# A change to a kernel

A Trainium2 kernel in raw Bass. Each change is traced through the code before it is run; then its result is given, and at the end why.

## The inputs

From the reference program:

~~~python
kernel_name = 'mk_sandwich_d2_jaxref_r8_1a3faf'
~~~

The reference program's inputs, by name, type and shape:

~~~text
L0_attn_x: float32 [1, 2048, 128]
L0_attn_WQ: float32 [128, 128]
L0_attn_WK: float32 [128, 128]
L0_attn_WV: float32 [128, 128]
L0_attn_WO: float32 [128, 128]
L0_ffn_fast_b: float32 [16, 16]
L0_ffn_w_fc: float32 [512, 128]
L0_ffn_w_proj: float32 [128, 512]
L0_ffn_u: float32 [512, 16]
L0_ffn_v: float32 [16, 128]
L0_ffn_gate: float32 []
L1_attn_W_in: float32 [512, 128]
L1_attn_conv_w: float32 [256, 1, 4]
L1_attn_conv_b: float32 [256]
L1_attn_W_x: float32 [96, 256]
L1_attn_W_dt: float32 [256, 64]
L1_attn_b_dt: float32 [256]
L1_attn_A_log: float32 [256, 16]
L1_attn_D_param: float32 [256]
L1_attn_W_out: float32 [128, 256]
L1_ffn_W: float32 [128, 128]
L1_ffn_b: float32 [128]
L1_ffn_lora_down: float32 [4, 100]
L1_ffn_lora_up: float32 [50, 4]
L1_ffn_down_aux: float32 [100, 128]
L1_ffn_up_aux: float32 [128, 50]
~~~

## The kernel

This version passes the check below. Parts that the changes do not touch are left out, as marked.

~~~python
from contextlib import ExitStack
import numpy as np
import concourse.bass as bass
from concourse import mybir
ALU = mybir.AluOpType
ACT = mybir.ActivationFunctionType
AX = mybir.AxisListType
F32 = mybir.dt.float32
BF16 = mybir.dt.bfloat16
I32 = mybir.dt.int32
P = 128
S = 2048
D = 128
HEADS, DK = 16, 8
TILES = S // P
CW = 512
# ... lines 17 to 22 left out
DI, NST, DTR, CONV = 256, 16, 64, 4
HALVES = DI // P
# ... lines 25 to 36 left out
GROUPS = DI // CPG
PAIRS = GROUPS // 2
SUBS = 32 // CPG
def build(nc, a):
    ctx = ExitStack()
    with ctx:
        def sb(name, shape, dt=F32):
            return ctx.enter_context(nc.sbuf_tensor(name, shape, dt))
        def sem(name):
            return ctx.enter_context(nc.semaphore(name))
        banks = ctx.enter_context(nc.psum_tensor("bank", [P, 8, CW], F32))
        bank = [banks[:, i, :] for i in range(8)]
        st_bank = bank[0:3]
        pv_ps = bank[7]
# ... lines 51 to 54 left out
        xT = sb("xT", [P, 4 + S])
        xTc = [xT[:, 4 + CW * c:4 + CW * (c + 1)] for c in range(CHUNKS)]
# ... lines 57 to 61 left out
        arena_q = sb("arena_q", [P, 8192])
        arena_k = sb("arena_k", [P, 8192])
        arena_v = sb("arena_v", [P, 8192])
        qs = arena_q[:, 0:4096].bitcast(BF16).rearrange("p (b h t) -> p b h t", b=2, h=8)
        ks = arena_k[:, :].bitcast(BF16).rearrange("p (h t) -> p h t", h=8)
        vaug = arena_v[:, :].rearrange("p (j h e) -> p j h e", j=TILES, h=HEADS)
        parts = sb("parts", [P, 2, 2, 3, CW], BF16)
        probs = sb("probs", [P, 3, 4, CW])
        maxcol = sb("maxcol", [P, 2, TPC, 4, CHUNKS])
        rowmax = sb("rowmax", [P, 2, TPC, 4])
# ... lines 72 to 78 stand in the diff
        attnT = sb("attnT", [P, CW])
        sub = xT[:, 4:].rearrange("p (i e) -> p i e", e=D)
        xc = arena_q[:, 0:4096].rearrange("p (h t) -> p h t", h=2)
        sz = arena_q[:, 4096:8192].rearrange("p (h t) -> p h t", h=2)
        delta = arena_k[:, 0:4096].rearrange("p (h t) -> p h t", h=2)
        dxc = arena_k[:, 4096:8192].rearrange("p (h t) -> p h t", h=2)
        ring = arena_v[:, :].rearrange("p (r t) -> p r t", t=CW)
        NB, NH, NHC = 2, 2, 4
        bu_ring = [ring[:, i:i + 2, :] for i in (0, 2)]
        h_ring = [ring[:, i:i + 2, :] for i in (4, 6)]
        hc_ring = [ring[:, i:i + 2, :] for i in (8, 10, 12, 14)]
# ... lines 90 to 93 left out
        sp_a, sp_b = ring[:, 0:2, :], ring[:, 2:4, :]
        carry = sb("carry", [P, GROUPS])
        relu = probs[:, 0, :, :]
        relu2 = probs[:, 1:3, :, :]
        ident = sb("ident", [P, P])
# ... lines 99 to 109 left out
        w_fc = probs[:, 0, 0, :].rearrange("p (m e) -> p m e", m=HT)
        w_pj = probs[:, 0, 1, :]
# ... lines 112 to 115 left out
        w_in = probs[:, 0, 2, :].rearrange("p (m e) -> p m e", m=4)
        conv_w = sb("conv_w", [P, HALVES, CONV])
        conv_b = sb("conv_b", [P, HALVES])
        w_x = probs[0:96, 0, 3, 0:DI]
# ... lines 120 to 124 left out
        w_out = probs[:, 0, 3, DI:]
        w_l = probs[:, 1, 0, 0:D]
        b_l = sb("b_l", [1, D])
        l_down = sb("l_down", [LR, DDIM])
        l_up = sb("l_up", [UDIM, LR])
        d_aux = probs[0:DDIM, 1, 0, D:2 * D]
        u_aux = probs[:, 1, 0, 2 * D:2 * D + UDIM]
        tern_fc = attn[:, 0, :, :]
        tern_pj = attn[:, 1, :, :].rearrange("p i e -> p (i e)")
        tmp_w = nrm[:, :, :, :].rearrange("p a i e -> p a (i e)")
        scl = sb("scl", [P, 3, HT + 1])
        fcT = sb("fcT", [P, HIDDEN])
        pjT = sb("pjT", [P, HT, D])
# ... lines 138 to 145 stand in the diff
        woutT = sb("woutT", [P, HALVES, D])
        neg_a = sb("neg_a", [P, HALVES, NST])
        neg_ag = sb("neg_ag", [P, GROUPS])
        a_max = sb("a_max", [P, HALVES])
        ldT = probs[0:DDIM, 1, 2, 16:16 + LR]
        luT = probs[0:LR, 1, 2, 32:32 + UDIM]
        uaT = probs[0:UDIM, 1, 2, 2 * D:3 * D]
        r1 = probs[0:LR, 1, 2, 3 * D:4 * D]
        r2 = probs[0:UDIM, 1, 3, 0:D]
        wlT = sb("wlT", [P, D])
        bmax = sb("bmax", [P, CHUNKS, TPC])
        diag = ring[:, 4, :].rearrange("p (i t) -> p i t", i=TPC)
        bnd_a, bnd_b, bnd_h = ring[:, 5:7, :], ring[:, 7:9, :], ring[:, 9:11, :]
        y_a, y_b = probs[:, 0, 0:2, :], probs[:, 0, 2, :]
        d_diag = probs[:, 2, 0, 0:DI].rearrange("p (h e) -> p h e", h=HALVES)
        bnd_c = sb("bnd_c", [P, HALVES])
        bnd_m = sb("bnd_m", [P, CHUNKS])
        over = sb("over", [P, 1])
        over_i = sb("over_i", [1, 1], I32)
        eps_col = sb("eps_col", [P, 1])
        h_last, h_next = sb("h_last", [P, 1]), sb("h_next", [P, 1])
        two_ones = float(np.array([0x3F803F80], np.uint32).view(np.float32)[0])
        def q_bank(c, m):
            return bank[(1 if c % 2 == 0 else 4) + m]
        def prep_bank(n):
            return bank[6 + n % 2]
        dxc_ps = banks[:, 0:2, :]
        y_ps = bank[6]
        tail_ps = bank[7]
        def mamba_bank(c):
            return bank[3] if c else bank[7]
        def bmax_bank(c):
            return bank[1] if c < CHUNKS - 1 else bank[6]
        def decay_bank(m):
            return bank[2 + m % 4]
# ... lines 181 to 187 left out
        wqkv_in, weights_in = sem("wqkv_in"), sem("weights_in")
        N_WEIGHTS = 22
# ... lines 190 to 200 left out
        prep_dve, prep_pe, prep_act = sem("prep_dve"), sem("prep_pe"), sem("prep_act")
        qkv_ps, v_taken, parts_done = sem("qkv_ps"), sem("v_taken"), sem("parts_done")
        hi_done, resid_done, mid_done = sem("hi_done"), sem("resid_done"), sem("mid_done")
        parts_stored = [sem(f"parts_stored{c}") for c in range(CHUNKS)]
        stacked = [sem(f"stacked{c}") for c in range(CHUNKS)]
        pads = sem("pads")
        scores_ps, scores_max = sem("scores_ps"), sem("scores_max")
        max_parts, maxT_ps, maxT_done = sem("max_parts"), sem("maxT_ps"), sem("maxT_done")
        max_rows = [sem(f"max_rows{i}") for i in range(2)]
        sT_ps, exp_done, pv_done, pv_taken = sem("sT_ps"), sem("exp_done"), sem("pv_done"), sem("pv_taken")
        oT_ps, attn_done, attnT_ps, attnT_done = sem("oT_ps"), sem("attn_done"), sem("attnT_ps"), sem("attnT_done")
# ... lines 212 to 217 stand in the diff
        dt_ps, sp_a_done, sp_exp, sp_ln, delta_done, dxc_done = (sem(n) for n in ("dt_ps", "sp_a_done", "sp_exp", "sp_ln", "delta_done", "dxc_done"))
        bt_ps, diag_done, bm_ps, bnd_b_done, bnd_abs, bnd_exp, bnd_done = (sem(n) for n in ("bt_ps", "diag_done", "bm_ps", "bnd_b_done", "bnd_abs", "bnd_exp", "bnd_done"))
        over_done, over_ps, flag_done = sem("over_done"), sem("over_ps"), sem("flag_done")
        delta_ps, dxc_in, decay_done, bu_done, h_done, hc_done, hc_used = (
            sem(n) for n in ("delta_ps", "dxc_in", "decay_done", "bu_done", "h_done", "hc_done", "hc_used"))
        y_done, yout_ps, fin_ps, stored = (sem(n) for n in ("y_done", "yout_ps", "fin_ps", "stored"))
        clip_done, carry_set, carry_done, y_sum, y_clip = (sem(n) for n in ("clip_done", "carry_set", "carry_done", "y_sum", "y_clip"))
        d_ready = sem("d_ready")
        eps_set = sem("eps_set")
# ... lines 227 to 298 left out
        def in_round(k, lag):
            return 0 <= k - lag < CHUNKS
# ... lines 301 to 306 left out
        def _(sp):
# ... lines 308 to 313 left out
            d = lambda dst, src, **k: sp.dma_start(dst, src, **k).then_inc(weights_in, 16)
            d(w_fc[:], a["L0_ffn_w_fc"].rearrange("(m p) e -> p m e", p=P))
            d(w_pj[:], a["L0_ffn_w_proj"])
            d(w_in[:], a["L1_attn_W_in"].rearrange("(m p) e -> p m e", p=P))
            d(conv_w[:], a["L1_attn_conv_w"].rearrange("(h p) o k -> p h (o k)", p=P))
            d(conv_b[:], a["L1_attn_conv_b"].rearrange("(h p) -> p h", p=P), allow_slow_non_contiguous=True)
# ... lines 320 to 377 left out
            for c in range(CHUNKS):
                t = slice(CW * c, CW * (c + 1))
# ... lines 380 to 391 left out
        def _(pool):
# ... lines 393 to 395 left out
            chained(nc.gpsimd.memset(ident[:], 1.0), 1)
            chained(nc.gpsimd.affine_select(out=ident[:], in_=ident[:], compare_op=ALU.is_equal, fill=0.0, base=0,
                                            pattern=[[-1, P]], channel_multiplier=1), 2)
            nc.gpsimd.memset(ones[:], 1.0).then_inc(consts, 1)
            nc.gpsimd.memset(xT[:, 0:4], 0.0).then_inc(consts, 1)
            nc.gpsimd.tensor_copy(ident_b[:], ident[:]).then_inc(consts, 1)
            nc.gpsimd.tensor_scalar(centre[:], ident[:], 1.0 / D, None, ALU.subtract).then_inc(consts, 1)
# ... lines 403 to 431 left out
            for u, (c, quad) in enumerate(unit):
                if c and quad == 0:
                    pool.wait_ge(xn_done[0], CHUNKS)
                    for c2 in ((0,), (1,), (2, 3))[c - 1]:
                        for i in range(TPC * c2, TPC * (c2 + 1)):
                            ins = nc.gpsimd.tensor_scalar(x[:, i, :], x[:, i, :], moments[:, i, 0:1], None, ALU.subtract)
                        ins.then_inc(x_centred, 1)
                for j in range(TPC * c, steps[u]):
                    s_ = step_base[u] + j
                    q0 = P * (j - TPC * c)
                    for m in range(2):
                        pool.wait_ge(exp_done, 4 * s_ + 2 * m + 2)
# ... lines 444 to 450 stand in the diff
                        if k >= 2:
                            pool.wait_ge(pj_ps, k - 1)
                        nc.gpsimd.tensor_tensor(relu2[:, k % 2, m, :], relu[:, m, :], relu[:, m, :],
                                                ALU.mult).then_inc(relu2_done, 1)
            def clip_input(q):
                b = bu_ring[q % NB]
                pool.wait_ge(bu_done, q + 1)
                nc.gpsimd.tensor_scalar(b, b, 10.0, -10.0, ALU.min, ALU.max).then_inc(clip_done, 1)
            pool.wait_ge(weights_in, 16 * N_WEIGHTS)
            pool.wait_ge(pj_ps, CHUNKS)
            for hf in range(HALVES):
                nc.gpsimd.tensor_scalar(d_diag[:, hf, :], ident[:, :], d_par[:, hf:hf + 1], None,
                                        ALU.mult).then_inc(d_ready, 1)
            def gate_y(c, hf):
# ... lines 465 to 469 left out
                nc.gpsimd.tensor_tensor(now, y_a[:, hf, :], now, ALU.mult).then_inc(y_done, 1)
            def add_normed(c, n, done):
                xs = x[:, TPC * c:TPC * (c + 1), :]
                pool.wait_ge(nrm_done, n)
                nc.gpsimd.tensor_tensor(xs, xs, nrm[:, 0, :, :], ALU.add).then_inc(done, 1)
            def weigh_states(q):
                t = slice(CW * (q // PAIRS), CW * (q // PAIRS + 1))
# ... lines 477 to 480 left out
                nc.gpsimd.tensor_tensor(hc_ring[q % NHC], h_ring[q % NH], c_of_t, ALU.mult).then_inc(hc_done, 1)
# ... lines 482 to 499 left out
            for i in range(S // P - TPC, S // P):
                ins = nc.gpsimd.tensor_scalar(x[:, i, :], x[:, i, :], moments[:, i, 0:1], None, ALU.add)
            ins.then_inc(x_uncentred, 1)
        @block.tensor
        def _(pe):
            mm, tr = pe.matmul, pe.transpose
            def transposed_chunk(k, c, src, dst):
                for i in range(TPC):
                    ins = tr(dst[:, P * i:P * (i + 1)], src[:, c % 2, i, :], ident[:, :])
                ins.then_inc(xT_ps[k], 1)
            def qkv(c):
# ... lines 511 to 513 left out
                transposed_chunk(0, c, xn, bank[0])
# ... lines 515 to 521 left out
                mm(q_bank(c, 0), w_qkvo[:, 0, :], xTc[c], start=True, stop=True).then_inc(qkv_ps, 1)
                mm(q_bank(c, 1), w_qkvo[:, 1, :], xTc[c], start=True, stop=True).then_inc(qkv_ps, 1)
                for i in range(TPC):
                    ins = mm(bank[3][:, P * i:P * (i + 1)], xTc[c][:, P * i:P * (i + 1)], w_qkvo[:, 2, :],
# ... lines 526 to 530 left out
            def slot(n):
                if n >= 2:
                    pe.wait_ge(prep_act, n - 1)
                return prep_bank(n)
            pe.wait_ge(weights_in, 16 * N_WEIGHTS)
            b0 = slot(0)
            for m in range(HT):
                ins = tr(b0[0:RANK, P * m:P * (m + 1)], w_u[:, m, :], ident[:, :])
            ins.then_inc(prep_pe, 1)
            b1 = slot(1)
            tr(b1[0:RANK, 0:RANK], fb[:, :], ident[0:RANK, 0:RANK])
            tr(b1[0:DDIM, 32:32 + LR], l_down[:, :], ident[0:LR, 0:LR])
            tr(b1[0:LR, 64:64 + UDIM], l_up[:, :], ident[0:UDIM, 0:UDIM])
            tr(b1[:, 2 * P:2 * P + GROUPS], a_rows[:, :], ident[0:GROUPS, 0:GROUPS])
            mm(b1[0:UDIM, P:2 * P], u_aux[:, :], centre[:, :], start=True, stop=True).then_inc(prep_pe, 1)
            b2 = slot(2)
            for i in range(2):
                tr(b2[:, P * i:P * (i + 1)], w_in[:, 2 + i, :], ident[:, :])
            for i in range(2):
                ins = mm(b2[:, 2 * P + P * i:3 * P + P * i], w_out[:, P * i:P * (i + 1)], centre[:, :], start=False,
                         stop=(i == 1), skip_group_check=True)
            ins.then_inc(prep_pe, 1)
            b3 = slot(3)
            for i in range(2):
                tr(b3[:, P * i:P * i + 96], w_x[:, P * i:P * (i + 1)], ident[0:96, 0:96])
            for i in range(2):
# ... lines 557 to 571 stand in the diff
            for m in range(HT):
                ins = mm(b6[:, P * m:P * (m + 1)], tern_pj[:, P * m:P * (m + 1)], centre[:, :], start=(m == 0),
                         stop=(m == HT - 1), skip_group_check=True)
            ins.then_inc(prep_pe, 1)
            b7 = slot(7)
            mm(b7[0:RANK, 0:D], fbT[:, :], w_v[:, :], start=True, stop=True)
            mm(b7[0:LR, P:2 * P], ldT[:, :], d_aux[:, :], start=True, stop=True,
               skip_group_check=True).then_inc(prep_pe, 1)
            b8 = slot(8)
            pe.wait_ge(prep_act, 8)
            mm(b8[0:UDIM, 0:D], luT[:, :], r1[:, :], start=True, stop=True).then_inc(prep_pe, 1)
            b9 = slot(9)
            pe.wait_ge(prep_dve, 3)
            for m in range(HT):
                mm(b9[:, P * m:P * (m + 1)], tern_fc[:, m, :], ident[:, :], start=(m == 0), stop=False,
                   skip_group_check=True)
                ins = mm(b9[:, P * m:P * (m + 1)], q1[:, :], uT[:, P * m:P * (m + 1)], start=False,
                         stop=(m == HT - 1), skip_group_check=True)
            ins.then_inc(prep_pe, 1)
            b10 = slot(10)
            pe.wait_ge(prep_act, 9)
            mm(b10[:, 0:D], w_l[:, :], centre[:, :], start=True, stop=False)
            mm(b10[:, 0:D], r2[:, :], uaT[:, :], start=False, stop=True).then_inc(prep_pe, 1)
# ... lines 595 to 612 left out
            def scores(v, p):
# ... lines 614 to 622 left out
                for par in range(2):
                    r = HALF * par
                    ins = mm(b[:, par, 0:w], qs[r:r + ROWS, c % 2, 2 * quad + m, P * i:P * (i + 1)],
                             ks[r:r + ROWS, 2 * quad + m, CW * g:CW * g + w], start=True, stop=not on_diag)
                if on_diag:
                    for one, cut in ((ident_b, mask_qk), (ident_s, mask_s)):
                        for par in range(2):
                            r = HALF * par
                            ins = mm(b[:, par, w - P:w], one[r:r + HALF, :], cut[r:r + HALF, :], start=False,
                                     stop=(one is ident_s))
                ins.then_inc(scores_ps, 1)
            def scores_T(u, j, m):
                c, quad = unit[u]
                q0 = CW - queries(c, j)
                for par in range(2):
# ... lines 638 to 641 left out
                    mm(st_bank[g % 3][:, q0:CW], ks[r:r + ROWS + 3, 2 * quad + m, P * j:P * (j + 1)],
                       qs[r:r + ROWS + 3, c % 2, 2 * quad + m, q0:CW], start=True, stop=True).then_inc(sT_ps, 1)
            def weigh(u, j, part):
# ... lines 645 to 655 left out
                for n in range(4):
                    ins = mm(pv_ps[32 * n:32 * n + 32, lo:hi], vaug[:, j, 4 * quad + n, :],
                             probs[:, s % 3, n, lo:hi], start=(j == 0 and part == 0),
# ... lines 659 to 662 left out
            def turn_max(v):
# ... lines 664 to 666 left out
                for i in range(TPC):
                    ins = tr(m16[0:12, P * i:P * (i + 1)], maxparts[:, v % 2, i, :, :].rearrange("p n s -> p (n s)"),
                             ident_b[:, :])
                ins.then_inc(maxT_ps, 1)
            def turn_out(u):
# ... lines 672 to 674 left out
                for i in range(TPC):
                    ins = tr(b[:, 0, P * i:P * (i + 1)], oT[:, u % 2, P * i:P * (i + 1)], ident[:, :])
                ins.then_inc(oT_ps, 1)
            def project_out(c):
# ... lines 679 to 682 left out
                for i in range(TPC):
                    ins = tr(b[:, 0, P * i:P * (i + 1)], attn[:, c % 2, i, :], ident[:, :])
                ins.then_inc(attnT_ps, 1)
                pe.wait_ge(attnT_done, c + 1)
                for i in range(TPC):
                    ins = mm(b[:, 1, P * i:P * (i + 1)], attnT[:, P * i:P * (i + 1)], w_qkvo[:, 3, :],
# ... lines 689 to 719 left out
            def up(c, part=range(HT)):
                pe.wait_ge(xT_done[1], c + 1)
                for m in part:
                    if HT * c + m >= 2:
                        pe.wait_ge(relu_done, HT * c + m - 1)
                    mm(bank[1 + m % 2], fcT[:, P * m:P * (m + 1)], xTc[c], start=True, stop=True).then_inc(fc_ps, 1)
            def down(c):
                pe.wait_ge(relu2_done, HT * (c + 1))
                if c:
                    pe.wait_ge(x2_done, c)
                if c >= 2:
                    pe.wait_ge(xT_done[2], c)
                for i in range(TPC):
                    for m in range(HT):
                        ins = mm(bank[3][:, P * i:P * (i + 1)], relu2[:, c % 2, m, P * i:P * (i + 1)], pjT[:, m, :],
                                 start=(i == 0 and m == 0), stop=(m == HT - 1), skip_group_check=True)
# ... lines 736 to 749 stand in the diff
                mm(bank[6 + hf], zT[:, P * hf:P * (hf + 1)], xTc[c], start=True, stop=True).then_inc(pre_ps, 1)
            def mamba_transpose(c):
                pe.wait_ge(xn_done[2], c + 1)
                if c:
# ... lines 754 to 760 stand in the diff
                             start=(hf == 0), stop=(hf == HALVES - 1))
                ins.then_inc(dtl_ps, 1)
            def dt_projection(c):
                pe.wait_ge(dtl_done, c + 1)
# ... lines 765 to 771 stand in the diff
                ins.then_inc(bt_ps, 1)
            def spread_bmax(c):
                pe.wait_ge(diag_done, c + 1)
                if c < CHUNKS - 1:
                    pe.wait_ge(relu_done, HT * CHUNKS)
                if c:
                    pe.wait_ge(bnd_b_done, 2 * c)
                for i in range(TPC):
                    ins = mm(bmax_bank(c)[:, P * i:P * (i + 1)], ones[:, :], diag[:, i, :], start=(i == 0),
                             stop=(i == TPC - 1), skip_group_check=True)
                ins.then_inc(bm_ps, 1)
            def spread(dst, src, m):
                c, hf, blk, sub = group_of(m)
                rows = slice(32 * blk, 32 * blk + 32)
                return mm(dst, sel[rows, sub, :], src[rows, hf, CW * c:CW * (c + 1)], start=True, stop=True,
# ... lines 787 to 814 left out
            def sum_states(q):
                if q % (PAIRS // HALVES) == 0 and q:
                    pe.wait_ge(y_sum, q // (PAIRS // HALVES))
                if q % (PAIRS // HALVES) == 0:
                    c, hf, _, _ = group_of(2 * q)
                    pe.wait_ge(d_ready, HALVES)
                    mm(y_ps, d_diag[:, hf, :], xc[:, hf, CW * c:CW * (c + 1)], start=True, stop=True)
                pe.wait_ge(hc_done, q + 2)
                for m in range(2 * q, 2 * q + 4):
                    _, _, blk, sub = group_of(m)
                    mm(y_ps[32 * blk:32 * blk + 32, :], gather[:, sub, :], hc_ring[m // 2 % NHC][:, m % 2, :],
                       start=False, stop=(sub == SUBS - 1), tile_position=(0, 32 * blk),
                       skip_group_check=True).then_inc(hc_used, 1)
            def out_projection(c):
                if c:
                    pe.wait_ge(nrm_done, 2 * c)
                for hf in range(HALVES):
                    pe.wait_ge(y_done, 2 * c + hf + 1)
                    for i in range(TPC):
                        t1 = CW * c + P * i
                        ins = mm(tail_ps[:, P * i:P * (i + 1)], sz[:, hf, t1:t1 + P], woutT[:, hf, :],
# ... lines 836 to 840 left out
            def last_linear(c):
                pe.wait_ge(xT_done[3], c + 1)
                mm(tail_ps, ones[0:1, :], b_l[:, :].rearrange("p (a e) -> p a e", a=1).to_broadcast([1, TPC, D]),
                   start=True, stop=True)
                for i in range(TPC):
                    ins = mm(tail_ps[:, P * i:P * (i + 1)], xTc[c][:, P * i:P * (i + 1)], wlT[:, :],
                             start=False, stop=True, skip_group_check=True)
                ins.then_inc(fin_ps, 1)
            for k in range(ROUNDS):
# ... lines 850 to 853 left out
                elif in_round(k, 0):
                    up(k)
                if k == 1:
                    pe.wait_ge(sub_done, CHUNKS)
                if in_round(k + 1, 0):
                    up_transpose(k + 1, bank[0])
                if k == 0:
                    project_out(CHUNKS - 1)
                if k == ROUNDS - 1:
# ... lines 863 to 883 stand in the diff
            pe.wait_ge(flag_done, 1)
            pe.wait_ge(bnd_b_done, 2 * CHUNKS)
            for q in range(Q):
                c, i = divmod(q, PAIRS)
                if q + 1 < Q:
                    spread_both(q + 1)
                if q >= SUM_LAG and q % 2 == 1:
                    sum_states(q - SUM_LAG)
                if c and i == YOUT_AT:
# ... lines 893 to 902 left out
        def _(act):
            f = nc.scalar.activation
            def ln_rstd(k, c):
                t = TILES * k + TPC * c
                act.wait_ge(moments_of[k], c + 1)
                f(lnvar[:, t:t + TPC], moments[:, t:t + TPC, 1], ACT.Ln, bias=eps_col[:, 0:1]).then_inc(lnvar_of[k], 1)
                act.wait_ge(lnvar_of[k], c + 1)
                f(rstd[:, t:t + TPC], lnvar[:, t:t + TPC], ACT.Exp, scale=-0.5).then_inc(rstd_of[k], 1)
            def take_xT(k, c, src):
                act.wait_ge(xT_ps[k], c + 1)
                f(xTc[c], src, ACT.Copy).then_inc(xT_done[k], 1)
# ... lines 914 to 920 left out
            def square_rstd(k, c):
# ... lines 922 to 924 left out
                f(lnvar[:, t:t + TPC], squares[:, n:n + TPC], ACT.Ln, bias=eps_col[:, 0:1],
                  scale=1.0 / D).then_inc(lnvar_of[k], 1)
                act.wait_ge(lnvar_of[k], c + 1)
                f(rstd[:, t:t + TPC], lnvar[:, t:t + TPC], ACT.Exp, scale=-0.5).then_inc(rstd_of[k], 1)
                act.wait_ge(rstd_of[k], c + 1)
            def finish_on_act(c, i):
# ... lines 931 to 933 left out
                if i == NORM5:
# ... lines 935 to 939 left out
                    for t in range(TPC):
                        r = TILES * 5 + TPC * c + t
                        ins = f(nrm[:, 0, t, :], tail_tile(t), ACT.Copy, scale=rstd[:, r:r + 1])
# ... lines 943 to 946 left out
                if i == NORM6:
# ... lines 948 to 950 left out
                    for t in range(TPC):
                        r = TILES * 6 + TPC * c + t
                        ins = f(xn[:, c % 2, t, :], x[:, TPC * c + t, :], ACT.Copy, scale=rstd[:, r:r + 1])
# ... lines 954 to 959 left out
                if i == NORM7:
# ... lines 961 to 964 left out
                    for t in range(TPC):
                        r = TILES * 7 + TPC * c + t
                        ins = f(nrm[:, 0, t, :], tail_tile(t), ACT.Identity, scale=rstd[:, r:r + 1],
                                bias=moments[:, TPC * c + t, 0:1])
# ... lines 969 to 973 left out
            def take_qkv(c):
                take_xT(0, c, bank[0])
                if c >= 2:
                    act.wait_ge(parts_stored[c - 2], 32)
                for m in range(2):
                    act.wait_ge(qkv_ps, 3 * c + m + 1)
                    f(parts[:, c % 2, m, 0, :], q_bank(c, m), ACT.Copy).then_inc(hi_done, 1)
                act.wait_ge(qkv_ps, 3 * c + 3)
                act.wait_ge(consts, 15)
                f(vaug[:, TPC * c:TPC * (c + 1), :, 0:DK],
                  bank[3].rearrange("p (i h d) -> p i h d", i=TPC, h=HEADS), ACT.Copy).then_inc(v_taken, 1)
            def middle_parts(c):
                for m in range(2):
                    act.wait_ge(resid_done, 2 * c + m + 1)
                    f(parts[:, c % 2, m, 1, :], resid[:, m, :], ACT.Copy).then_inc(mid_done, 1)
# ... lines 989 to 991 left out
            def took(ins):
                ins.then_inc(prep_act, 1)
            act.wait_ge(weights_in, 16 * N_WEIGHTS)
            f(neg_a[:, :, :], a_log[:, :, :], ACT.Exp).then_inc(act_step, 1)
            act.wait_ge(prep_pe, 1)
            took(f(uT[:, :], prep_bank(0)[0:RANK, :], ACT.Copy))
            act.wait_ge(prep_pe, 2)
            b1 = prep_bank(1)
            f(fbT[:, :], b1[0:RANK, 0:RANK], ACT.Copy)
            f(neg_ag[:, :], b1[:, 2 * P:2 * P + GROUPS], ACT.Exp)
            f(ldT[:, :], b1[0:DDIM, 32:32 + LR], ACT.Copy)
            f(luT[:, :], b1[0:LR, 64:64 + UDIM], ACT.Copy)
            took(f(uaT[:, :], b1[0:UDIM, P:2 * P], ACT.Copy))
            act.wait_ge(prep_pe, 3)
            b2 = prep_bank(2)
            f(zT[:, :], b2[:, 0:2 * P], ACT.Copy)
            took(f(woutT[:, :, :].rearrange("p h e -> p (h e)"), b2[:, 2 * P:4 * P], ACT.Copy))
            act.wait_ge(prep_pe, 4)
            b3 = prep_bank(3)
            wx_ps = b3[:, 0:2 * P].rearrange("p (h e) -> p h e", h=2)
            f(wxT[:, :, :], wx_ps[:, :, 0:96], ACT.Copy)
# ... lines 1013 to 1021 stand in the diff
            act.wait_ge(prep_pe, 8)
            f(q1[:, :], prep_bank(7)[0:RANK, 0:D], ACT.Copy, scale=gate[0:RANK, 0:1])
            took(f(r1[:, :], prep_bank(7)[0:LR, P:2 * P], ACT.Copy))
            act.wait_ge(prep_pe, 9)
            took(f(r2[:, :], prep_bank(8)[0:UDIM, 0:D], ACT.Copy))
            middle_parts(2)
            middle_parts(3)
            act.wait_ge(prep_pe, 10)
            took(f(fcT[:, :], prep_bank(9), ACT.Copy))
            act.wait_ge(prep_pe, 11)
            took(f(wlT[:, :], prep_bank(10)[:, 0:D], ACT.Copy))
            def take_max(u):
# ... lines 1034 to 1036 left out
                f(maxT[:, u % 2, :], job_banks("max", u)[:, 0, :].bitcast(BF16)[0:12, 0:CW],
                  ACT.Copy).then_inc(maxT_done, 1)
            def take_out(u):
# ... lines 1040 to 1042 left out
                f(oT[:, u % 2, :], pv_ps, ACT.Copy).then_inc(pv_taken, 1)
            def take_projection(c):
# ... lines 1045 to 1048 left out
                f(attnT[:, :], b[:, 0, :], ACT.Copy).then_inc(attnT_done, 1)
                act.wait_ge(wo_ps, c + 1)
                f(sub[:, TPC * c:TPC * (c + 1), :].rearrange("p i e -> p (i e)"), b[:, 1, :],
                  ACT.Copy).then_inc(sub_done, 1)
            for u in range(FIRST - 1):
                take_max(u)
            for u, (c, _) in enumerate(unit):
                for j in range(steps[u]):
                    s_ = step_base[u] + j
                    q0 = max(0, P * (j - TPC * c))
                    for n in range(4):
                        act.wait_ge(sT_ps, 4 * s_ + n + 1)
                        if s_ >= 3:
                            act.wait_ge(pv_done, s_ - 2)
                        f(probs[:, s_ % 3, n, q0:CW], st_bank[(4 * s_ + n) % 3][:, q0:CW],
                          ACT.Exp, scale=DK ** -0.5).then_inc(exp_done, 1)
                        if n == 1 and j == 1 and u:
                            take_out(u - 1)
                    for v in turn_at[s_]:
                        take_max(v)
                    if j == 3 and u and u % QUADS == 0:
                        take_projection(u // QUADS - 1)
                    if s_ in EARLY:
# ... lines 1072 to 1077 stand in the diff
                        act.wait_ge(fc_ps, HT * k + m + 1)
                        if k:
                            act.wait_ge(relu2_done, HT * (k - 1) + m + 1)
                        f(relu[:, m, :], bank[1 + m % 2], ACT.Relu).then_inc(relu_done, 1)
                        if k == 2 and m == 0:
                            ln_rstd(3, 0)
                    if k == 2:
                        ln_rstd(4, 0)
                    if k + 1 < CHUNKS:
                        take_xT(1, k + 1, bank[0])
                    if k == 0:
                        take_projection(CHUNKS - 1)
                    if k == 1:
                        ln_rstd(1, CHUNKS - 1)
# ... lines 1092 to 1097 stand in the diff
                        act.wait_ge(delta_done, 2 * c + hf + 1)
                        if c:
                            act.wait_ge(bnd_done, c)
                        act.wait_ge(prep_dve, 4)
                        f(bnd_a[:, hf, :], delta[:, hf, CW * c:CW * (c + 1)], ACT.Exp,
                          scale=a_max[:, hf:hf + 1]).then_inc(bnd_exp, 1)
                    for hf in range(HALVES):
                        act.wait_ge(dxc_done, 2 * c + hf + 1)
                        f(bnd_h[:, hf, :], dxc[:, hf, CW * c:CW * (c + 1)], ACT.Abs).then_inc(bnd_abs, 1)
                if in_round(k, 1) and k > 1:
                    ln_rstd(3, k - 1)
                    ln_rstd(4, k - 1)
                if in_round(k, 2):
# ... lines 1111 to 1121 stand in the diff
                        act.wait_ge(bt_ps, c - 1)
                        act.wait_ge(bc_kept, 16 * (c - 1))
                    f(dtl[:, c % 2, :], bank[0][0:96, :], ACT.Copy).then_inc(dtl_done, 1)
                    act.wait_ge(pre_ps, 4 * c + 4)
                    f(sz[:, 1, t], bank[7], ACT.Silu).then_inc(silu_done, 1)
                    if in_round(k, 1):
                        take_xT(2, k - 1, mamba_bank(k - 1))
                    nc.scalar.preload_act_table_set("natural_log_exp_and_others")
# ... lines 1130 to 1135 stand in the diff
            def decay(q):
                for m in (2 * q, 2 * q + 1):
                    c, hf, blk, sub = group_of(m)
                    g = GROUPS // HALVES * hf + SUBS * blk + sub
                    act.wait_ge(delta_ps, m + 1)
                    f(decay_bank(m), decay_bank(m), ACT.Exp, scale=neg_ag[:, g:g + 1]).then_inc(decay_done, 1)
            def keep_last(q):
                r = 2 * (q % PAIRS)
                if q == 0:
                    act.wait_ge(carry_set, 1)
                act.wait_ge(h_done, 2 * (q + 1))
                f(carry[:, r:r + 2], h_ring[q % NH][:, :, CW - 1], ACT.Copy).then_inc(carry_done, 1)
            def take_y(c, hf):
# ... lines 1149 to 1151 left out
                f(y_a[:, hf, :], y_ps, ACT.Copy).then_inc(y_sum, 1)
# ... lines 1153 to 1168 left out
        def _(dve):
# ... lines 1170 to 1184 left out
            def normalised(k, c, tile_of, out):
                t = TILES * k + TPC * c
                dve.wait_ge(rstd_of[k], c + 1)
                for i in range(TPC):
                    ins = v.tensor_scalar(out[:, c % 2, i, :], tile_of(i), moments[:, t + i, 0:1],
                                          rstd[:, t + i:t + i + 1], ALU.subtract, ALU.mult)
# ... lines 1191 to 1201 left out
            def post_norm(k, c, tile_of, done):
                t = TILES * k + TPC * c
                dve.wait_ge(rstd_of[k], c + 1)
                for i in range(TPC):
                    xs = x[:, TPC * c + i, :]
                    ins = v.scalar_tensor_tensor(xs, tile_of(i), rstd[:, t + i:t + i + 1], xs, ALU.mult, ALU.add)
# ... lines 1208 to 1219 left out
                    dve.wait_ge(mid_done, 2 * c + m + 1)
                    v.tensor_tensor(parts[:, c % 2, m, 2, :], resid[:, m, :], parts[:, c % 2, m, 1, :],
                                    ALU.subtract).then_inc(parts_done, 1)
            for c in range(CHUNKS):
                dve.wait_ge(x_in[c], 16)
                pre_stats(0, c)
            pre_norm(0, 0, 0)
            pre_norm(0, 0, 1)
            residual(0)
            pre_norm(0, 0, 2)
# ... lines 1230 to 1239 stand in the diff
            chained(v.tensor_reduce(scl[:, 0, HT:HT + 1], w_pj[:, :], AX.X, ALU.add, apply_absolute_value=True))
            v.tensor_scalar(scl[:, 1, 0:HT], scl[:, 0, 0:HT], 1.0 / D, EPS, ALU.mult, ALU.max)
            chained(v.tensor_scalar(scl[:, 1, HT:HT + 1], scl[:, 0, HT:HT + 1], 1.0 / HIDDEN, EPS, ALU.mult, ALU.max))
            chained(v.tensor_scalar(scl[:, 2, :], scl[:, 1, :], 0.5, None, ALU.mult))
            chained(v.tensor_scalar(scl[:, 0, :], scl[:, 1, :], -0.5, None, ALU.mult))
            def ternary(out, w, col):
                n = w.shape[1]
                chained(v.tensor_scalar(tmp_w[:, 0, 0:n], w, scl[:, 2, col:col + 1], None, ALU.is_gt))
                chained(v.scalar_tensor_tensor(tmp_w[:, 1, 0:n], w, scl[:, 0, col:col + 1], tmp_w[:, 0, 0:n],
                                               ALU.is_lt, ALU.subtract))
                chained(v.scalar_tensor_tensor(tmp_w[:, 0, 0:n], tmp_w[:, 1, 0:n], -1.0, w, ALU.mult, ALU.subtract))
                chained(v.tensor_tensor(tmp_w[:, 1, 0:n], w, tmp_w[:, 0, 0:n], ALU.add))
                return v.tensor_scalar(out, tmp_w[:, 1, 0:n], scl[:, 1, col:col + 1], None, ALU.mult)
            ternary(tern_pj[:, :], w_pj[:, :], HT).then_inc(prep_dve, 1)
            dve.wait_ge(prep_dve, 2)
# ... lines 1255 to 1258 left out
            ins.then_inc(prep_dve, 1)
            dve.wait_ge(act_step, 1)
            dve.wait_ge(prep_act, 2)
            v.tensor_scalar(neg_ag[:, :], neg_ag[:, :], -1.0, None, ALU.mult)
            chained(v.tensor_scalar(neg_a[:, :, :], neg_a[:, :, :], -1.0, None, ALU.mult))
            v.tensor_reduce(a_max[:, :], neg_a[:, :, :], AX.X, ALU.max).then_inc(prep_dve, 1)
# ... lines 1265 to 1276 left out
            def finish_max(w_):
# ... lines 1278 to 1282 left out
                chained(v.tensor_scalar(maxparts[:, b, :, :, 0], rowmax[:, b, :, :], -1.0, None, ALU.mult))
                chained(v.scalar_tensor_tensor(maxres[:, b, :, :], rowmax[:, b, :, :], -1.0, maxparts[:, b, :, :, 0],
                                               ALU.mult, ALU.subtract))
# ... lines 1286 to 1288 left out
            def take_heads(u):
# ... lines 1290 to 1295 left out
                v.tensor_tensor(attn[:, c % 2, :, 32 * quad:32 * quad + 32].rearrange("p i (n d) -> p i n d", n=4),
                                o[:, :, :, 0:DK],
                                rsum[:, u % 2, :, :].rearrange("p i (n a) -> p i n a", a=1).to_broadcast([P, TPC, 4, DK]),
                                ALU.mult).then_inc(attn_done, 1)
# ... lines 1300 to 1320 left out
            for u in range(UNITS):
                for j in range(steps[u]):
# ... lines 1323 to 1335 left out
                    if step_base[u] + j == EARLY[1]:
# ... lines 1337 to 1339 left out
                        v.tensor_copy(xTc[0], job_banks("project", CHUNKS - 1)[:, 1, :]).then_inc(xT_done[1], 1)
            take_heads(UNITS - 1)
            def scan_input(q):
# ... lines 1343 to 1349 left out
                v.tensor_tensor(bu_ring[q % NB], dxc_ps, b_of_t, ALU.mult).then_inc(bu_done, 1)
            def largest_b(c):
                dve.wait_ge(bt_ps, c + 1)
                chained(v.tensor_reduce(bmax[:, c, :], bank[6][:, 0:TPC * NST].rearrange("p (i n) -> p i n", i=TPC),
# ... lines 1354 to 1356 left out
                for i in range(TPC):
                    ins = v.tensor_scalar(diag[:, i, :], ident[:, :], bmax[:, c, i:i + 1], None, ALU.mult)
                ins.then_inc(diag_done, 1)
            def take_dt(c):
                for hf in range(HALVES):
                    dve.wait_ge(dt_ps, 2 * c + hf + 1)
                    v.tensor_scalar(sp_a[:, hf, :], bank[4 + hf], b_dt[:, hf:hf + 1], 20.0, ALU.add,
                                    ALU.min).then_inc(sp_a_done, 1)
            def take_delta(c):
                for hf in range(HALVES):
                    dve.wait_ge(sp_ln, 2 * c + hf + 1)
                    v.tensor_scalar(delta[:, hf, CW * c:CW * (c + 1)], sp_a[:, hf, :], 1e-4, 10.0, ALU.add,
                                    ALU.min).then_inc(delta_done, 1)
                for hf in range(HALVES):
                    t = slice(CW * c, CW * (c + 1))
                    dve.wait_ge(delta_done, 2 * c + hf + 1)
                    v.tensor_tensor(dxc[:, hf, t], delta[:, hf, t], xc[:, hf, t], ALU.mult).then_inc(dxc_done, 1)
            def bound_input(c):
                dve.wait_ge(bm_ps, c + 1)
                for hf in range(HALVES):
                    dve.wait_ge(bnd_abs, 2 * c + hf + 1)
                    v.tensor_tensor(bnd_b[:, hf, :], bnd_h[:, hf, :], bmax_bank(c), ALU.mult).then_inc(bnd_b_done, 1)
            def bound_scan(c):
                dve.wait_ge(bnd_b_done, 2 * c + HALVES)
                chained(v.tensor_scalar(bnd_h[:, :, :], bnd_b[:, :, :], 10.0, None, ALU.min))
                for hf in range(HALVES):
                    dve.wait_ge(bnd_exp, 2 * c + hf + 1)
                    ins = v.tensor_tensor_scan(bnd_b[:, hf, :], bnd_a[:, hf, :], bnd_h[:, hf, :],
                                               bnd_c[:, hf:hf + 1] if c else 0.0, ALU.mult, ALU.add)
# ... lines 1386 to 1389 left out
            for k in range(ROUNDS):
# ... lines 1391 to 1394 left out
                if in_round(k, 1):
                    dve.wait_ge(pj_ps, k)
                    ln_stats(3, k - 1, ps_tile(bank[3]))
                    if k == 1:
                        pre_norm(2, 1, 3)
                    post_norm(3, k - 1, ps_tile(bank[3]), x2_done)
                    pre_stats(4, k - 1)
                    pre_norm(4, 2, k - 1)
                if in_round(k, 3):
                    bound_input(k - 3)
                if in_round(k, 2):
# ... lines 1406 to 1409 left out
                if in_round(k, 3):
                    bound_scan(k - 3)
                if in_round(k, 2):
# ... lines 1413 to 1434 left out
            def last_gate():
                now = sz[:, 1, CW * (CHUNKS - 1):]
                dve.wait_ge(y_clip, 2 * CHUNKS)
                v.tensor_tensor(now, y_b, now, ALU.mult).then_inc(y_done, 1)
            def last_weigh():
# ... lines 1440 to 1443 left out
                v.tensor_tensor(hc_ring[q % NHC], h_ring[q % NH], c_of_t, ALU.mult).then_inc(hc_done, 1)
            def last_add(k, done):
                for i in range(TPC):
                    n = TILES * k + S // P - TPC + i
                    xs = x[:, S // P - TPC + i, :]
                    ins = v.scalar_tensor_tensor(xs, tail_ps[:, P * i:P * (i + 1)], rstd[:, n:n + 1], xs,
                                                 ALU.mult, ALU.add)
# ... lines 1451 to 1467 left out
            def plain_scan(m):
                v.tensor_tensor_scan(h_ring[m // 2 % NH][:, m % 2, :], decay_bank(m), bu_ring[m // 2 % NB][:, m % 2, :],
                                     start_of(m), ALU.mult, ALU.add).then_inc(h_done, 1)
            def clipped_scan(m):
# ... lines 1472 to 1475 left out
                with dve.Fori(0, CW) as i:
                    v.scalar_tensor_tensor(h_next[:, :], dec[:, bass.ds(i, 1)], h_last[:, 0:1], bu[:, bass.ds(i, 1)],
                                           ALU.mult, ALU.add)
# ... lines 1479 to 1507 left out
~~~

## The check

Each version is built for the chip and then run in the instruction-level simulator with its race detector on. The run must end, and the outputs must be finite and agree with the reference within bounds. A version can fail by a data race, a semaphore race, a deadlock, NaN or inf, wrong values, a read of memory that it has not written, or a refusal by the build. The simulator fills memory that was never written with NaN and refuses most reads of bytes that still belong to an earlier tile.

## Change 1, to the kernel above

~~~diff
--- before.py
+++ after.py
@@ -72,7 +72,8 @@
         maxres = sb("maxres", [P, 2, TPC, 4])
         maxparts = sb("maxparts", [P, 2, TPC, 4, 3], BF16)
         maxT = sb("maxT", [12, 2, CW], BF16)
-        oT = sb("oT", [P, 2, CW])
+        xp = sb("xp", [P, 2, 4 + CW])
+        oT = xp[:, :, 4:]
         resid = oT
         rsum = sb("rsum", [P, 2, TPC, 4])
         attn = sb("attn", [P, 2, TPC, D])
@@ -138,8 +139,7 @@
         uT = probs[0:RANK, 1, 1, :]
         fbT = probs[0:RANK, 1, 2, 0:RANK]
         q1 = probs[0:RANK, 1, 2, D:2 * D]
-        w_tap = probs[:, 2, 0:2, :].rearrange("p a t -> p (a t)").rearrange("p (k h e) -> p k h e", k=CONV, h=HALVES)
-        tapT = sb("tapT", [P, CONV, DI])
+        xpT = sb("xpT", [P, HALVES, P])
         zT = sb("zT", [P, DI])
         wxT = sb("wxT", [P, HALVES, 96])
         wdtT = sb("wdtT", [DTR, DI])
@@ -212,6 +212,7 @@
         wo_ps, sub_done = sem("wo_ps"), sem("sub_done")
         x1_done, x2_done, x3_done, x4_done = (sem(f"x{i}_done") for i in range(1, 5))
         fc_ps, relu_done, relu2_done, pj_ps = sem("fc_ps"), sem("relu_done"), sem("relu2_done"), sem("pj_ps")
+        xp_done, tap_step, conv_done, x_kept = sem("xp_done"), sem("tap_step"), sem("conv_done"), sem("x_kept")
         pre_ps, silu_done = sem("pre_ps"), sem("silu_done")
         dtl_ps, dtl_done, bc_kept = sem("dtl_ps"), sem("dtl_done"), sem("bc_kept")
         bc_in = [sem(f"bc_in{c}") for c in range(CHUNKS)]
@@ -444,7 +445,28 @@
                         now = probs[:, s_ % 3, 2 * m:2 * m + 2, q0:q0 + P]
                         nc.gpsimd.affine_select(out=now, in_=now, compare_op=ALU.is_ge, fill=0.0, base=0,
                                                 pattern=[[0, 2], [1, P]], channel_multiplier=-1).then_inc(masked, 1)
+            taps = [0]
+            def tap(ins):
+                ins.then_inc(tap_step, 1)
+                taps[0] += 1
+                pool.wait_ge(tap_step, taps[0])
+            def convolve(c):
+                t = slice(CW * c, CW * (c + 1))
+                for hf in range(HALVES):
+                    pool.wait_ge(xp_done, 2 * c + hf + 1)
+                    y = xc[:, hf, t]
+                    tap(nc.gpsimd.tensor_scalar(y, xp[:, hf, 4:], conv_w[:, hf, CONV - 1:], None, ALU.mult))
+                    for k in range(CONV - 1):
+                        ins = nc.gpsimd.scalar_tensor_tensor(y, xp[:, hf, 1 + k:1 + k + CW], conv_w[:, hf, k:k + 1], y,
+                                                             ALU.mult, ALU.add)
+                        if k < CONV - 2:
+                            tap(ins)
+                    ins.then_inc(conv_done, 1)
+                nc.gpsimd.tensor_copy(xp[:, :, 1:4], xp[:, :, 1 + CW:4 + CW]).then_inc(x_kept, 1)
+            pool.wait_ge(weights_in, 16 * N_WEIGHTS)
             for k in range(ROUNDS):
+                if in_round(k, 2):
+                    convolve(k - 2)
                 if in_round(k, 0):
                     for m in range(HT):
                         pool.wait_ge(relu_done, HT * k + m + 1)
@@ -557,15 +579,8 @@
                 ins = tr(b3[0:DTR, 2 * P + P * i:3 * P + P * i], w_dt[:, i, :], ident[:, :])
             ins.then_inc(prep_pe, 1)
             qkv(2)
-            for g in range(2):
-                b = slot(4 + g)
-                if g == 0:
-                    pe.wait_ge(prep_dve, 1)
-                for k in range(2):
-                    for hf in range(HALVES):
-                        o = 2 * P * k + P * hf
-                        ins = tr(b[:, o:o + P], w_tap[:, 2 * g + k, hf, :], ident[:, :])
-                ins.then_inc(prep_pe, 1)
+            for hf in range(HALVES):
+                tr(slot(4 + hf)[:, 0:P], w_in[:, hf, :], ident[:, :]).then_inc(prep_pe, 1)
             qkv(3)
             b6 = slot(6)
             pe.wait_ge(prep_dve, 2)
@@ -736,14 +751,10 @@
                 ins.then_inc(pj_ps, 1)
             def in_projection(c):
                 pe.wait_ge(xT_done[2], c + 1)
-                t0 = 4 + CW * c - (CONV - 1)
                 for hf in range(HALVES):
                     if c:
                         pe.wait_ge(sp_a_done, 2 * (c - 1) + hf + 1)
-                    for k in range(CONV):
-                        ins = mm(bank[4 + hf], tapT[:, k, P * hf:P * (hf + 1)], xT[:, t0 + k:t0 + k + CW],
-                                 start=(k == 0), stop=(k == CONV - 1))
-                    ins.then_inc(pre_ps, 1)
+                    mm(bank[4 + hf], xpT[:, hf, :], xTc[c], start=True, stop=True).then_inc(pre_ps, 1)
             def z_projection(c, hf):
                 if c and hf == 0:
                     pe.wait_ge(diag_done, c)
@@ -754,7 +765,7 @@
                     pe.wait_ge(x2_done, c + 1)
                 transposed_chunk(2, c, attn, mamba_bank(c))
             def x_projection(c):
-                pe.wait_ge(silu_done, 4 * c + 2)
+                pe.wait_ge(silu_done, 4 * c + 3)
                 pe.wait_ge(xT_done[1], min(c + 4, CHUNKS))
                 for hf in range(HALVES):
                     ins = mm(bank[0][0:96, :], wxT[:, hf, :], xc[:, hf, CW * c:CW * (c + 1)],
@@ -765,7 +776,7 @@
                 for hf in range(HALVES):
                     mm(bank[4 + hf], wdtT[:, P * hf:P * (hf + 1)], dtl[0:DTR, c % 2, :], start=True,
                        stop=True).then_inc(dt_ps, 1)
-                pe.wait_ge(silu_done, 4 * c + 3)
+                pe.wait_ge(silu_done, 4 * c + 1)
                 for i in range(TPC):
                     ins = tr(bank[6][:, NST * i:NST * (i + 1)], dtl[DTR:DTR + NST, c % 2, P * i:P * (i + 1)],
                              ident[DTR:DTR + NST, DTR:DTR + NST])
@@ -863,21 +874,22 @@
                     scan_banks_free()
                     spread_dxc(0)
                     spread_delta(0)
+                if k == 2:
+                    mamba_transpose(0)
+                    in_projection(0)
                 if in_round(k, 1):
                     down(k - 1)
-                if k == 2:
-                    mamba_transpose(0)
                 if in_round(k, 2):
-                    in_projection(k - 2)
                     z_projection(k - 2, 0)
                 if in_round(k, 3):
                     spread_bmax(k - 3)
                 if in_round(k, 2):
                     x_projection(k - 2)
                     z_projection(k - 2, 1)
+                    dt_projection(k - 2)
                     if in_round(k, 1):
                         mamba_transpose(k - 1)
-                    dt_projection(k - 2)
+                        in_projection(k - 1)
             spread_dxc(1)
             pe.wait_ge(over_done, 1)
             mm(tail_ps[0:1, 0:1], over[:, :], ones[:, 0:1], start=True, stop=True).then_inc(over_ps, 1)
@@ -1013,9 +1025,9 @@
             took(f(wdtT[:, :], b3[0:DTR, 2 * P:4 * P], ACT.Copy))
             take_qkv(2)
             middle_parts(1)
-            for g in range(2):
-                act.wait_ge(prep_pe, 5 + g)
-                took(f(tapT[:, 2 * g:2 * g + 2, :].rearrange("p k d -> p (k d)"), prep_bank(4 + g), ACT.Copy))
+            for hf in range(HALVES):
+                act.wait_ge(prep_pe, 5 + hf)
+                took(f(xpT[:, hf, :], prep_bank(4 + hf)[:, 0:P], ACT.Copy))
             take_qkv(3)
             act.wait_ge(prep_pe, 7)
             took(f(pjT[:, :, :].rearrange("p m e -> p (m e)"), prep_bank(6), ACT.Copy))
@@ -1072,6 +1084,12 @@
                         for c2 in range(CHUNKS - 1):
                             ln_rstd(1 + EARLY.index(s_), c2)
             take_out(UNITS - 1)
+            def take_x_path(c):
+                if c:
+                    act.wait_ge(x_kept, c)
+                for hf in range(HALVES):
+                    act.wait_ge(pre_ps, 4 * c + hf + 1)
+                    f(xp[:, hf, 4:], bank[4 + hf], ACT.Copy).then_inc(xp_done, 1)
             for k in range(ROUNDS):
                 if in_round(k, 0):
                     for m in range(HT):
@@ -1092,6 +1110,7 @@
                         ln_rstd(2, CHUNKS - 1)
                 if k == 2:
                     take_xT(2, 0, mamba_bank(0))
+                    take_x_path(0)
                 if in_round(k, 3):
                     c = k - 3
                     for hf in range(HALVES):
@@ -1111,11 +1130,11 @@
                     c = k - 2
                     t = slice(CW * c, CW * (c + 1))
                     nc.scalar.preload_act_table_set("silu_and_others")
-                    for hf in range(HALVES):
-                        act.wait_ge(pre_ps, 4 * c + hf + 1)
-                        f(xc[:, hf, t], bank[4 + hf], ACT.Silu, bias=conv_b[:, hf:hf + 1]).then_inc(silu_done, 1)
                     act.wait_ge(pre_ps, 4 * c + 3)
                     f(sz[:, 0, t], bank[6], ACT.Silu).then_inc(silu_done, 1)
+                    for hf in range(HALVES):
+                        act.wait_ge(conv_done, 2 * c + hf + 1)
+                        f(xc[:, hf, t], xc[:, hf, t], ACT.Silu, bias=conv_b[:, hf:hf + 1]).then_inc(silu_done, 1)
                     act.wait_ge(dtl_ps, c + 1)
                     if c >= 2:
                         act.wait_ge(dt_ps, 2 * (c - 1))
@@ -1130,6 +1149,8 @@
                     for hf in range(HALVES):
                         act.wait_ge(sp_a_done, 2 * c + hf + 1)
                         f(sp_b[:, hf, :], sp_a[:, hf, :], ACT.Exp).then_inc(sp_exp, 1)
+                    if in_round(k, 1):
+                        take_x_path(k - 1)
                     for hf in range(HALVES):
                         act.wait_ge(sp_exp, 2 * c + hf + 1)
                         f(sp_a[:, hf, :], sp_b[:, hf, :], ACT.Ln, bias=1.0).then_inc(sp_ln, 1)
@@ -1230,10 +1251,7 @@
             low_parts(0)
             residual(1)
             dve.wait_ge(weights_in, 16 * N_WEIGHTS)
-            for k in range(CONV):
-                for hf in range(HALVES):
-                    ins = v.tensor_scalar(w_tap[:, k, hf, :], w_in[:, hf, :], conv_w[:, hf, k:k + 1], None, ALU.mult)
-            ins.then_inc(prep_dve, 1)
+            v.memset(xp[:, :, 0:4], 0.0).then_inc(prep_dve, 1)
             low_parts(1)
             pre_norm(0, 0, 3)
             v.tensor_reduce(scl[:, 0, 0:HT], w_fc[:, :, :], AX.X, ALU.add, apply_absolute_value=True)
~~~

### Trace

1. Inventory, in diff order.
   - `oT` becomes a view of the new `xp` [P,2,516]; `resid` follows it.
   - `w_tap` and `tapT` go; `xpT` [P,2,128] arrives.
   - New semaphores: `xp_done`, `tap_step`, `conv_done`, `x_kept`.
   - Pool gains `convolve(c)` and a `weights_in` wait; rounds 2 to 5 open with it.
   - PE prep slots 4 and 5 transpose `w_in[:, hf, :]`, and a `prep_dve` 1 wait goes.
   - `in_projection` uses one matmul per half in banks 4 and 5.
   - `silu_done` thresholds change to 4c+3 and 4c+1.
   - The PE round order changes.
   - ACT prep fills `xpT`; ACT gains `take_x_path`. Its silu order becomes sz0, xc0, xc1, sz1.
   - DVE replaces the tap products with `v.memset(xp[:, :, 0:4], 0.0)`.

2. Space: `tapT` took 4·256·4 = 4096 B per partition. `xpT` takes 1024 B and `xp` adds 32 B to the old `oT`. The kernel shrinks.

3. Does the memset damage `resid`, which is live in prep? `resid[:, m, :]` covers elements 4..515 and 520..1031 of `xp`. The memset covers 0..3 and 516..519. The bytes are disjoint, so ACT's reads in `middle_parts` are untouched.

4. Who orders the memset before Pool's first read? It increments `prep_dve` to 1, and the ternary result brings 2. PE waits `prep_dve` 2 before slot 6, and that PE stream later produces `pre_ps`, which leads ACT to `xp_done` and Pool to `xp_done` 1. The chain covers the zeros. Later `prep_dve` thresholds 2, 3 and 4 keep their numbers, since one increment replaced one increment.

5. Prep slots. `slot(4)` waits `prep_act` 3 and `slot(5)` waits 4. ACT reaches 4 at `wdtT`, ahead of its `prep_pe` 5 wait. PE raises `prep_pe` to 5 and 6; ACT waits 5+hf and raises `prep_act` to 5 and 6. Slots 6 and 7 still see the same counts. `w_in` was loaded under `weights_in`, which PE waited for. No cycle here.

6. Convolution arithmetic. x[t] sits at xp index 4+t. Tap k reads 1+k+t, which is x[t-3+k]; k=3 is `xp[:, hf, 4:]`. For c=0 indices 1..3 are zeros. The copy moves 513..515, the last three samples, to 1..3. The values match the old causal four-tap sum, with the bias still applied in Silu.

7. Pool dependencies on `y`. The tensor_scalar and taps k=0 and k=1 each pass `tap` and wait, three steps per half. The k=2 instruction therefore reads a completed `y`; it increments `conv_done` to 2c+hf+1, and ACT waits exactly that. `tap_step` reaches 6 per chunk and has one producer.

8. Can the carry copy overwrite `xp[:, 1, 3]` while the hf=1, k=2 tap reads it? No wait stands between them. The hazard is a write after a read on the same partitions. The Trainium skill's GPSIMD engine page says each core finishes its share of instruction N before starting N+1, and warns of a read of partitions that a different core wrote. Both instructions use the native partitions, so by that per-core order the read likely precedes the write, with no wait to prove it. Columns 513..515 are only read by the copy.

9. Reuse of `xp` by ACT. `take_x_path(c)` waits `x_kept` c before writing 4..515. For c=1 that is after convolve(0)'s copy, which follows all taps. Pool's next read of 1..3 passes through `x_kept`, ACT and `xp_done`. For c=0, PE's last `turn_out` read of `oT` precedes `pre_ps` on PE. Closed.

10. `xc` shares bytes with `qs`. Pool writes it only after `xp_done`, after `pre_ps`, issued after the score matmuls. In PE order those have completed. ACT's in-place Silu waits `conv_done`.

11. Bank hazards. `in_projection(0)` writes banks 4 and 5; the k=1 wait `sub_done` 4 lies before it. For c≥1 it waits `sp_a_done` 2(c-1)+hf+1, meaning DVE has drained that half of dt. `dt_projection(c)` rewrites banks 4 and 5 after `dtl_done`, which follows `x_projection`, which waits `silu_done` 4c+3. That follows conv and the ACT copies. Bank 6: sz0 is increment 4c+1, and the transposes wait 4c+1. Bank 7: sz1 of c-1 is 4c, covered by 4c+3 before `z_projection(c,1)`.

12. `pre_ps` numbering. PE order is in(0) 1,2; z(0,0) 3; z(0,1) 4; in(1) 5,6; then z(1,0) 7. The last is in(3) at k=4, 13 and 14, then z at k=5 giving 15 and 16. ACT's 4c+1..4c+4 all agree.

13. Does k=2 deadlock? PE: up(2), up_transpose(3), mamba_transpose(0), which waits `xn_done[2]` 1. DVE produces it in its k=1 round, needing `ln_rstd(3,0)` and `(4,0)`, both issued by ACT before `take_xT(2,0)`. ACT's relu at k=2 waits `relu2_done` 2·HT at most, supplied by Pool in k=1, before Pool blocks in convolve(0). ACT then fills `xp` and Pool proceeds. down(1) needs those relu2 results and `x2_done` 1. The round closes.

14. Middle round k=3. Pool does convolve(1), fed by `take_x_path(1)` at the end of ACT's k=2. That waits `pre_ps` 6, needing `sp_a_done` 2 from DVE `take_dt(0)`; DVE gets `dt_ps` because `dt_projection(0)` precedes `in_projection(1)`. ACT serves `take_xT(2,1)` earlier than `take_x_path(1)`. `take_delta` waits `sp_ln`, which comes after, but `in_projection(1)` does not need it. At k=5 neither `mamba_transpose` nor `take_x_path` runs on either side. Pool's convolve(3) uses `xp_done` 8.

15. Legality. The `conv_w` operands are [P,1], `xp` and `xc` are SBUF fp32, and no Pool operand is in PSUM. The Trainium skill does not say that `scalar_tensor_tensor` is barred from GPSIMD; the printed passing Pool code does not show it in use, so a build refusal stays a residual risk. The deciding builder behaviour is not printed. Some waits on `silu_done` may lie in left-out lines; four increments per chunk remain.

16. Weighing. No printed line leaves a cycle or unwritten read. The riskiest new access is the carry copy into `xp[:, :, 1:4]`: against the last tap it is left to Pool's per-core order, with no wait, and `act.wait_ge(x_kept, c)` closes ACT's refill. The forecast is a pass, with doubts about the new Pool instruction and left-out waits.

Verdict before the run: it passes the check (chance of passing: 77 in 100).

### Result

The version was refused by the build.

~~~text
ValueError: I-668: Engine Pool is invalid for TensorScalarPtr instruction. Must be DVE. A scalar_tensor_tensor runs only on the Vector engine (DVE), and the compiler refuses the program. Use nc.vector.scalar_tensor_tensor
  line 1524, in kernel: build(nc, aps)
  line 392, in build: @block.gpsimd
  line 469, in _: convolve(k - 2)
  line 460, in convolve: ins = nc.gpsimd.scalar_tensor_tensor(y, xp[:, hf, 1 + k:1 + k + CW], conv_w[:, hf, k:k + 1], y,
~~~

## Trying a fix

Step 15 of the trace already named this fault as its residual risk: the message refuses `nc.gpsimd.scalar_tensor_tensor` in `convolve`, reached from `convolve(k - 2)`, as a TensorScalarPtr on Pool. The repair has to keep the taps there through `tensor_scalar`, a scratch row and `tensor_tensor`.

~~~diff
--- before.py
+++ after.py
@@ -75,4 +75,5 @@
         xp = sb("xp", [P, 2, 4 + CW])
         oT = xp[:, :, 4:]
+        tap_out = sb("tap_out", [P, CW])
         resid = oT
         rsum = sb("rsum", [P, 2, TPC, 4])
@@ -458,9 +459,11 @@
                     tap(nc.gpsimd.tensor_scalar(y, xp[:, hf, 4:], conv_w[:, hf, CONV - 1:], None, ALU.mult))
                     for k in range(CONV - 1):
-                        ins = nc.gpsimd.scalar_tensor_tensor(y, xp[:, hf, 1 + k:1 + k + CW], conv_w[:, hf, k:k + 1], y,
-                                                             ALU.mult, ALU.add)
+                        tap(nc.gpsimd.tensor_scalar(tap_out[:, :], xp[:, hf, 1 + k:1 + k + CW], conv_w[:, hf, k:k + 1],
+                                                    None, ALU.mult))
+                        ins = nc.gpsimd.tensor_tensor(y, y, tap_out[:, :], ALU.add)
                         if k < CONV - 2:
                             tap(ins)
                     ins.then_inc(conv_done, 1)
+                    pool.wait_ge(conv_done, 2 * c + hf + 1)
                 nc.gpsimd.tensor_copy(xp[:, :, 1:4], xp[:, :, 1 + CW:4 + CW]).then_inc(x_kept, 1)
             pool.wait_ge(weights_in, 16 * N_WEIGHTS)
~~~

Both replacement forms already run on Pool in the passing kernel. Each product is complete before its add, and each add before the scratch is rewritten; the `conv_done` wait covers the last add of a half and the carry copy. `tap_out` takes 2048 B; with `xpT` and the pad, 3104 B replace the 4096 B of `tapT`. The main risk is a fault in the new round order, which the build refusal hid, or in a left-out wait. Chance of passing: 77 in 100.

The patched version passed the check.

The run confirms that the split form builds, keeps its values and passes the race detector; the patched version was not run on a chip. The patch cures the fault for the check and keeps the convolution on Pool. It gives up the fused form: each half now takes seven Pool instructions instead of four. Keeping the taps on Pool was a choice, made to preserve the aim of the change, and not something that the repair had to do: the message names `nc.vector.scalar_tensor_tensor` as the other remedy, which was not run here. No run tested the `conv_done` wait alone, so its need is not proven. The printed Pool code shows no second `scalar_tensor_tensor`.

## Why change 1 failed

The rule is the build's own: a `scalar_tensor_tensor` runs on the Vector engine only, whatever its dtypes, shapes and memories. Before the change nothing here could break it. The four taps were folded into `w_tap` by `v.tensor_scalar` and summed by PE matmuls, and every printed `scalar_tensor_tensor` was issued through `v`.

On a chip. The build refuses this version, so no program exists and nothing reaches a chip.

The trace in hindsight. Step 15 met the cause and let it go. It found no such use in the printed Pool code and left the refusal as "a residual risk", so legality was assumed, and step 16 forecast a pass on that assumption. The printed code showed a pattern: `v.scalar_tensor_tensor` carries the fused form, while Pool uses `tensor_scalar`, `tensor_tensor`, `tensor_copy`, `memset` and `affine_select`. That pattern is a warning and proves nothing; the rule itself must be known.

Step 8 left the carry copy to per-core order. The patched version waits for `conv_done` after each half, and so before that copy. Whether the race detector would have objected to the copy without a wait was not run, so step 8 is untested. The order of rounds that steps 12 to 14 traced held in the passing run.

To carry over. When a change moves arithmetic to Pool, check each new instruction by name against the engines the build accepts for it. A `scalar_tensor_tensor` either is issued on the Vector engine or, if the work is to stay on Pool, is split into forms that the build accepts there, such as the `tensor_scalar` and `tensor_tensor` used here, with waits for the intermediate result.
